# A change to a kernel

A Trainium2 kernel in Tile for eight cores. Each change is traced through the code before it is run; then its result is given, and at the end why.

## The inputs

From the reference program:

~~~python
kernel_name = 'mk_seq_preln_d2_jaxref_r4_616591'
~~~

The reference program's inputs, by name, type and shape, before any split over the cores:

~~~text
L0_attn_x: bfloat16 [4, 512, 1024]
L0_ffn_W_base: bfloat16 [1024, 1024]
L0_ffn_b_base: bfloat16 [1024]
L0_ffn_W_gate: bfloat16 [8, 1024]
L0_ffn_A: bfloat16 [8, 16, 1024]
L0_ffn_B: bfloat16 [8, 1024, 16]
L1_attn_wq_a: bfloat16 [256, 1024]
L1_attn_q_a_ln_w: bfloat16 [256]
L1_attn_wq_b: bfloat16 [4096, 256]
L1_attn_wkv_a: bfloat16 [128, 1024]
L1_attn_kv_a_ln_w: bfloat16 [64]
L1_attn_wkv_b: bfloat16 [6144, 64]
L1_attn_wo: bfloat16 [1024, 4096]
L1_ffn_W: bfloat16 [1024, 1024]
L1_ffn_b: bfloat16 [1024]
L1_ffn_A: bfloat16 [8, 16, 1024]
L1_ffn_B: bfloat16 [8, 1024, 16]
L1_ffn_router_W: bfloat16 [8, 1024]
L1_ffn_router_b: bfloat16 [8]
~~~

## The kernel

This version passes the check below.

~~~python
import contextlib
import math
import ml_dtypes
import numpy as np
import concourse.bass as bass
from concourse import mybir
from concourse.libnrt import PhysicalAddress
from concourse.replica_groups import get_dma_mask_from_physical, logical_to_physical_core_id
BF = mybir.dt.bfloat16
FH = mybir.dt.float16
F32 = mybir.dt.float32
I32 = mybir.dt.int32
ACT = mybir.ActivationFunctionType
ALU = mybir.AluOpType
AX = mybir.AxisListType
C4 = 11
GROUP = [list(range(8))]
SM_SCALE = 128 ** -0.5 * (0.1 * math.log(128.0) + 1.0) ** 2
W8 = ("core_a", "core_b", "hbm")
def input_shard_spec():
    return {
        "L0_ffn_W_base": (W8, None),
        "L0_ffn_W_gate": (None, W8),
        "L0_ffn_A": (None, None, W8),
        "L0_ffn_B": (None, W8, None),
        "L1_attn_wq_a": (None, W8),
        "L1_attn_wkv_a": (None, W8),
        "L1_attn_wq_b": (W8, None),
        "L1_attn_wkv_b": (W8, None),
        "L1_attn_wo": (None, W8),
        "L1_ffn_W": (W8, None),
        "L1_ffn_A": (None, None, W8),
        "L1_ffn_B": (None, W8, None),
        "L1_ffn_router_W": (None, W8),
    }
def _rope_tables():
    dim, base, factor = 64, 10000.0, 128.0
    def corr(r):
        return dim * math.log(2048 / (r * 2 * math.pi)) / (2 * math.log(base))
    low = max(math.floor(corr(32.0)), 0)
    high = min(math.ceil(corr(1.0)), dim - 1)
    hi = high + 0.001 if low == high else float(high)
    ramp = np.clip((np.arange(dim // 2, dtype=np.float32) - low) / (hi - low), 0.0, 1.0)
    keep = 1.0 - ramp
    extra = 1.0 / base ** (np.arange(0, dim, 2, dtype=np.float32) / dim)
    inv = extra / factor * (1.0 - keep) + extra * keep
    fr = np.outer(np.arange(512, dtype=np.float32), inv)
    emb = np.concatenate([fr, fr], -1)
    return np.cos(emb).astype(np.float32), np.sin(emb).astype(np.float32)
def _tables():
    p = np.arange(128)
    pairs = [(n, m) for n in range(4) for m in range(n, 4)]
    selg = np.zeros((128, 10, 64), np.float32)
    for k, (n, m) in enumerate(pairs):
        for lh in range(2):
            for c in {n * 4 + m, m * 4 + n}:
                selg[lh * 64:(lh + 1) * 64, k, lh * 32 + c] = 1.0
    perm = np.zeros((64, 64), np.float32)
    for j in range(32):
        perm[2 * j, j] = 1.0
        perm[2 * j + 1, j + 32] = 1.0
    rot = np.concatenate([-perm[:, 32:], perm[:, :32]], 1)
    pm = np.zeros((128, 192), np.float32)
    pm[:64, :64] = np.eye(64)
    pm[64:, 64:128] = perm
    pm[64:, 128:] = rot
    cb = np.concatenate([np.eye(128), pm, selg.reshape(128, 640)], 1).astype(ml_dtypes.bfloat16)
    m64 = np.zeros((128, 4, 16), np.float32)
    par = np.zeros((128, 128), np.float32)
    for i in range(128):
        h, q = i // 16, i % 16
        m64[i, h // 2, q] = 1.0
        par[i, (h % 2) * 64:(h % 2) * 64 + 64] = 1.0
    selr = np.zeros((128, 16), np.float32)
    selr[p, p % 16] = 1.0
    ch = np.concatenate([np.eye(128), m64.reshape(128, 64), par, selr], 1).astype(np.float16)
    pair = np.zeros((128, 128), np.float32)
    pair[p, p % 64] = 0.5
    pair[p, p % 64 + 64] = 0.5
    i2 = np.zeros((128, 2), np.float32)
    i2[:2] = np.eye(2)
    cf = np.concatenate([pair, i2], 1).astype(np.float32)
    cos, sin = _rope_tables()
    pf = np.zeros((8, 128, 386), np.float32)
    mk = np.zeros((8, 128, 128), np.float32)
    q = p % 16
    for r in range(8):
        pos = np.tile(8 * np.arange(64) + r, 2)
        pf[r, :64, 0:128] = 1.0
        pf[r, 64:, 0:128] = cos[pos].T
        pf[r, :64, 128:256] = sin[pos].T
        pf[r, 64:, 128:256] = sin[pos].T
        pf[r, :, 256:320] = cos[pos]
        pf[r, :, 320:384] = sin[pos]
        inr = ((pos >= 179) & (pos < 511)).astype(np.float32)
        for n2 in range(2):
            pf[r, n2 * 64:(n2 + 1) * 64, 384 + n2] = inr[:64]
        for rk in range(8):
            for ck in range(16):
                bad = (ck > q) | ((ck == q) & (rk > r))
                mk[r, :, rk * 16 + ck] = np.where(bad, 1e30, 0.0)
    return cb, ch, cf, pf, mk.astype(ml_dtypes.bfloat16)
def kernel(tc, ins, outs):
    nc = tc.nc
    out = outs[0]
    pid = nc.partition_id()
    cb_np, ch_np, cf_np, pf_np, mk_np = _tables()
    cb_d, ch_d, cf_d = nc.inline_tensor(cb_np, "tab_cb"), nc.inline_tensor(ch_np, "tab_ch"), nc.inline_tensor(cf_np, "tab_cf")
    pf_d, mk_d = nc.inline_tensor(pf_np, "tab_pf"), nc.inline_tensor(mk_np, "tab_mk")
    V, S, G, T = nc.vector, nc.scalar, nc.gpsimd, nc.tensor
    def bc(ap, shape):
        return ap.to_broadcast(shape)
    with tc.sbuf_pool(name="keep", bufs=1) as kp, tc.psum_pool(name="ps", bufs=2) as ps, \
            tc.sbuf_pool(name="wk", bufs=2) as wk:
        def ps_s():
            return ps.tile([128, 512], F32, name="s", tag="s", bufs=3)
        def ps_a(shape, dt):
            return ps.tile(shape, dt, name="a", tag="a")
        def ps_o(shape, dt=F32):
            return ps.tile(shape, dt, name="o", tag="o", bufs=1)
        def ps_f(shape, dt=F32):
            return ps.tile(shape, dt, name="f", tag="f", bufs=2)
        def c4(dt, cols, name):
            return wk.tile([128, cols], dt, name=name, tag="c4", bufs=C4)
        gr = kp.tile([128, 1024], FH, name="gr")
        w0 = kp.tile([128, 8, 1288], BF, name="w0")
        qa = kp.tile([128, 8, 448], BF, name="qa")
        wq = kp.tile([128, 8, 2, 768], FH, name="wq")
        wov = kp.tile([128, 8, 2, 1024], FH, name="wov")
        w1 = kp.tile([128, 8, 1288], BF, name="w1")
        kall = kp.tile([128, 2, 8, 128], FH, name="kall")
        rall = kp.tile([2, 2, 8, 8], F32, name="rall")
        e16 = kp.tile([128, 8192], BF, name="e16")
        won = e16[:, 0:4096].rearrange("p (b v) -> p b v", b=8)
        woT = e16[:, 4096:8192].rearrange("p (h d) -> p h d", h=4)
        yall = [e16[:].rearrange("p (r d) -> p r d", r=8),
                wq[:].rearrange("p r a f -> p (r a f)")[:, 0:8192].bitcast(BF).rearrange("p (r d) -> p r d", r=8)]
        kp2 = [gr[:].rearrange("p (a k) -> p a k", a=8), w0[:].rearrange("p r f -> p (r f)")[:, 4096:5120].bitcast(FH).rearrange("p (a k) -> p a k", a=8)]
        oT = w0[:].rearrange("p r f -> p (r f)")[:, 0:4096].bitcast(FH).rearrange("p (t h k) -> p t h k", t=2, h=16)
        cb = kp.tile([128, 960], BF, name="cb")
        ch = kp.tile([128, 336], FH, name="ch")
        cf = kp.tile([128, 130], F32, name="cf")
        pf = kp.tile([128, 386], F32, name="pf")
        mk = kp.tile([128, 128], BF, name="mk")
        x = kp.tile([128, 2, 1024], F32, name="x")
        idb, pmx, selg = cb[:, 0:128], cb[:, 128:320], cb[:, 320:960].rearrange("p (k c) -> p k c", k=10)
        idh, m64, par = ch[:, 0:128], ch[:, 128:192], ch[:, 192:320]
        selr, pairm, id2 = ch[:, 320:336], cf[:, 0:128], cf[0:2, 128:130]
        cosq, sinq, cosk, sink = pf[:, 0:128], pf[:, 128:256], pf[:, 256:320], pf[:, 320:384]
        def rsqrt(dst, src, eps, k):
            q_ = wk.tile([128, 4, 4], F32, name="rsq", bufs=6)
            v, y, a, z = (q_[:, j, 0:k] for j in range(4))
            V.tensor_scalar(v, src, eps, 256.0, op0=ALU.add, op1=ALU.mult)
            V.tensor_scalar(y.bitcast(I32), v.bitcast(I32), -0.5, 1597463007.0, op0=ALU.mult, op1=ALU.add)
            for src_, dst_, cst in ((y, z, 3.0), (z, dst, 12.0)):
                if k == 1:
                    V.scalar_tensor_tensor(a, v, src_, src_, op0=ALU.mult, op1=ALU.mult)
                else:
                    V.tensor_tensor(a, v, src_, op=ALU.mult)
                    V.tensor_tensor(a, a, src_, op=ALU.mult)
                V.scalar_tensor_tensor(dst_, a, cst, src_, op0=ALU.subtract, op1=ALU.mult)
        with tc.collective(replica_groups=GROUP, sems=14,
                           shared_outs=[t[:] for t in (gr, w0, qa, wq, wov, w1, kall, rall, e16)]) as cc:
            sems = list(cc.sems)
            def bcast(k, dst, src, pat):
                inc = cc.remote_dma_broadcast_einops(dst, src, remote_sem=sems[k], repeat=pat)
                cc.wait_inc(sems[k], inc, acquire=[dst])
            xA = c4(BF, 2048, "xA")[:].rearrange("p (n l) -> p n l", n=4)
            xB = c4(BF, 2048, "xB")[:].rearrange("p (t l) -> p t l", t=2)
            xv = ins["L0_attn_x"].rearrange("b (c r) l -> r c b l", r=8)[bass.ds(pid, 1)].rearrange("o c b l -> (o c) b l")
            for lh in range(2):
                (nc.sync, nc.scalar)[lh].dma_start(out=xA[lh * 64:(lh + 1) * 64], in_=xv[:, :, lh * 512:(lh + 1) * 512])
            warm = kp.tile([1, 1], F32, name="warm")
            G.memset(warm[:], 0.0)
            S.activation(warm[:], warm[:], ACT.Exp)
            nc.sync.dma_start(out=cf[:], in_=cf_d[:, :])
            nc.sync.dma_start(out=cb[:], in_=cb_d[:, :])
            nc.sync.dma_start(out=ch[:], in_=ch_d[:, :])
            n0 = c4(BF, 1664, "n0")
            n1 = c4(BF, 1536, "n1")
            n2_ = c4(BF, 2048, "n2")
            W0n, A0n, B0n, qan, kan = n0[:, 0:1024], n0[:, 1024:1152], n0[:, 1152:1280], n0[:, 1280:1536], n0[:, 1536:1664]
            W1n, A1n, B1n, gn = n1[:, 0:1024], n1[:, 1024:1152], n1[:, 1152:1280], n1[0:8, 1280:1536]
            qbn, qrhs, wvn = n2_[:, 0:1024], n2_[:, 1024:1792], n2_[:, 1792:2048]
            qan, gn = qan.rearrange("p (b d) -> p b d", b=2), gn.rearrange("p (b d) -> p b d", b=2)
            qbn, qrhs, wvn = qbn.rearrange("p (h d) -> p h d", h=4), qrhs.rearrange("p (h d) -> p h d", h=4), wvn.rearrange("p (h d) -> p h d", h=4)
            nc.sync.dma_start(out=W0n, in_=ins["L0_ffn_W_base"][:, :])
            nc.sync.dma_start(out=A0n, in_=ins["L0_ffn_A"].rearrange("e r d -> (e r) d"))
            nc.sync.dma_start(out=gn[:, 0], in_=ins["L0_ffn_W_gate"][:, :])
            nc.sync.dma_start(out=gn[:, 1], in_=ins["L1_ffn_router_W"][:, :])
            xvt = xv.rearrange("c (t n) l -> c n t l", n=2)
            for k in range(2):
                nc.sync.dma_start(out=xB[k * 64:(k + 1) * 64], in_=xvt[:, k])
            G.memset(qrhs, 0.0)
            wkvb = ins["L1_attn_wkv_b"].rearrange("(h p) d -> p h d", p=192)
            nc.sync.dma_start(out=qrhs[0:64, :, 0:64], in_=wkvb[0:64])
            nc.sync.dma_start(out=wvn, in_=wkvb[64:192])
            qw16 = kp.tile([128, 2], BF, name="qw16")
            nc.sync.dma_start(out=qw16[:], in_=ins["L1_attn_q_a_ln_w"].rearrange("(b p) -> p b", p=128))
            nc.sync.dma_start(out=won, in_=ins["L1_attn_wo"].rearrange("(b p) v -> p b v", p=128))
            bia = kp.tile([1, 2, 1024], BF, name="bia")
            nc.sync.dma_start(out=bia[:, 0], in_=ins["L0_ffn_b_base"][:].unsqueeze(0))
            nc.sync.dma_start(out=bia[:, 1], in_=ins["L1_ffn_b"][:].unsqueeze(0))
            nc.sync.dma_start(out=pf[:], in_=pf_d[bass.ds(pid, 1)].rearrange("o p f -> (o p) f"))
            nc.sync.dma_start(out=mk[:], in_=mk_d[bass.ds(pid, 1)].rearrange("o p f -> (o p) f"))
            kw16 = kp.tile([128, 64], BF, name="kw16")
            nc.sync.dma_start(out=kw16[:], in_=ins["L1_attn_kv_a_ln_w"][:].unsqueeze(0).to_broadcast([128, 64]))
            rb16 = kp.tile([2, 8], BF, name="rb16")
            nc.sync.dma_start(out=rb16[:], in_=ins["L1_ffn_router_b"][:].unsqueeze(0).to_broadcast([2, 8]))
            nc.sync.dma_start(out=W1n, in_=ins["L1_ffn_W"][:, :])
            nc.sync.dma_start(out=A1n, in_=ins["L1_ffn_A"].rearrange("e r d -> (e r) d"))
            nc.sync.dma_start(out=B1n.rearrange("p (e r) -> p e r", e=8), in_=ins["L1_ffn_B"].rearrange("e o r -> o e r"))
            rb8 = kp.tile([2, 8], F32, name="rb8")
            G.tensor_scalar(rb8[:], rb16[:], 0.125, None, op0=ALU.mult)
            win = kp.tile([128, 2], FH, name="win")
            G.tensor_copy(win[:], pf[:, 384:386])
            for h in range(4):
                G.tensor_copy(qrhs[64:128, h, 64:192], pmx[64:128, 64:192])
            ones = kp.tile([1, 128], BF, name="ones")
            G.memset(ones[:], 1.0)
            lhz = kall[:].rearrange("p t r k -> p (t r k)")[:, 0:512]
            V.memset(lhz, 0.0)
            def keep_warm(n, src):
                pz = ps_s()
                for _ in range(n):
                    T.matmul(pz[:], src[:, 0:128], src, start=True, stop=True, skip_group_check=True)
            keep_warm(12, lhz)
            ET = mybir.EngineType
            whole = contextlib.ExitStack()
            whole.enter_context(tc.manual_schedule(engines={ET.Pool}))
            early = contextlib.ExitStack()
            early.enter_context(tc.manual_schedule(engines={ET.PE}))
            st = wk.tile([128, 4, 6], F32, name="st", bufs=1)
            mv = wk.tile([128, 4, 2], F32, name="mv", bufs=1)
            me = wk.tile([128, 4, 2], F32, name="me", bufs=1)
            jk = wk.tile([128, 512], FH, name="jk", tag="pp", bufs=4)
            for n in (2, 3):
                S.activation(jk[:], xA[:, n], ACT.Identity, scale=1.0 / 512, accum_out=me[:, n, 0:1])
                S.activation(jk[:], xA[:, n], ACT.Square, scale=512.0 ** -0.5, accum_out=me[:, n, 1:2])
            nc.scalar.dma_start(out=B0n.rearrange("p (e r) -> p e r", e=8), in_=ins["L0_ffn_B"].rearrange("e o r -> o e r"))
            nc.scalar.dma_start(out=qan, in_=ins["L1_attn_wq_a"].rearrange("(b p) d -> p b d", p=128))
            nc.scalar.dma_start(out=kan, in_=ins["L1_attn_wkv_a"][:, :])
            nc.scalar.dma_start(out=qbn, in_=ins["L1_attn_wq_b"].rearrange("(h p) d -> p h d", p=128))
            for n in range(2):
                V.bn_stats(st[:, n], xA[:, n])
                V.bn_aggr(mv[:, n], st[:, n])
            V.tensor_copy(me[:, 0:2, 0], mv[:, 0:2, 0])
            V.tensor_tensor(me[:, 0:2, 1], mv[:, 0:2, 0], mv[:, 0:2, 0], op=ALU.mult)
            V.tensor_tensor(me[:, 0:2, 1], me[:, 0:2, 1], mv[:, 0:2, 1], op=ALU.add)
            pst = ps_o([128, 8])
            T.matmul(pst[:], pairm, me[:].rearrange("p n k -> p (n k)"), start=True, stop=True)
            keep_warm(7, cb[:, 320:832])
            mr = wk.tile([128, 4, 2], F32, name="mr", bufs=1)
            V.tensor_copy(mr[:], pst[:].rearrange("p (n k) -> p n k", k=2))
            m2 = wk.tile([128, 4], F32, name="m2", bufs=1)
            V.tensor_tensor(m2[:], mr[:, :, 0], mr[:, :, 0], op=ALU.mult)
            V.tensor_tensor(m2[:], mr[:, :, 1], m2[:], op=ALU.subtract)
            rsqrt(mr[:, :, 1], m2[:], 1e-5, 4)
            V.scalar_tensor_tensor(m2[:], mr[:, :, 0], -1.0, mr[:, :, 1], op0=ALU.mult, op1=ALU.mult)
            hA = c4(FH, 2048, "hA")[:].rearrange("p (n l) -> p n l", n=4)
            psg = ps_o([64, 512])
            prods = []
            for n in range(3, -1, -1):
                w = 4 - n
                if n < 2:
                    S.activation(hA[:, n], xA[:, n], ACT.Identity, scale=mr[:, n, 1:2], bias=m2[:, n:n + 1])
                else:
                    V.tensor_scalar(hA[:, n], xA[:, n], mr[:, n, 0:1], mr[:, n, 1:2], op0=ALU.subtract, op1=ALU.mult)
                prod = c4(FH, 2048, "prod")[:].rearrange("p (j l) -> p j l", j=4)
                for j0 in range(0, w, 2):
                    j1 = min(j0 + 2, w) if n == 0 else w
                    if j0 < 2 or n == 0:
                        (G if n == 3 else V).tensor_tensor(prod[:, j0:j1], bc(hA[:, n:n + 1], [128, j1 - j0, 512]), hA[:, n + j0:n + j1], op=ALU.mult)
                base = sum(4 - j for j in range(n))
                prods.append([(selg[:, base + j], prod[:, j]) for j in range(w)])
            early.close()
            early.enter_context(tc.manual_schedule(engines={ET.PE, ET.DVE, ET.Activation}))
            mms = prods[1] + prods[2] + prods[0] + prods[3]
            for k, (sel_, prod_) in enumerate(mms):
                T.matmul(psg[:], sel_, prod_, start=(k == 0), stop=(k == 9))
            gs = wk.tile([128, 1024], FH, name="gs", tag="pp", bufs=4)
            for lh in range(2):
                S.activation(gs[0:16, lh * 512:(lh + 1) * 512], psg[lh * 32:lh * 32 + 16], ACT.Copy, scale=512.0 ** -0.5)
            bcast(0, gr[:], gs[0:16, :], "R p f -> S (R p) f")
            hT = c4(FH, 2048, "hT")[:].rearrange("p (a j n c) -> p a j n c", a=2, j=4, n=4)
            for j in range(4):
                pt = ps_a([128, 4, 2, 64], FH)
                for n in range(4):
                    T.transpose(pt[:, n].rearrange("p a c -> p (a c)"), hA[:, n, j * 128:(j + 1) * 128], idh)
                S.copy(hT[:, :, j].rearrange("p a n c -> p n a c"), pt[:])
            s1 = c4(BF, 1288, "s1")
            pt = ps_a([128, 1024], BF)
            for b in range(8):
                T.transpose(pt[:, b * 128:(b + 1) * 128], W0n[:, b * 128:(b + 1) * 128], idb)
            S.copy(s1[:, 0:1024], pt[:])
            pt = ps_a([128, 1024], BF)
            T.transpose(pt[:, 0:128], B0n, idb)
            T.transpose(pt[:, 128:256], A0n, idb)
            T.transpose(pt[:, 256:264], gn[:, 0], idb[0:8, 0:8])
            T.transpose(pt[:, 264:272], gn[:, 1], idb[0:8, 0:8])
            V.tensor_copy(s1[:, 1024:1288], pt[:, 0:264])
            bcast(1, w0[:], s1[:, 0:1288], "R p f -> S p R f")
            s5 = c4(BF, 1288, "s5")
            V.tensor_copy(s5[:, 1280:1288], pt[:, 264:272])
            s2 = c4(BF, 448, "s2")
            pt = ps_a([128, 1024], BF)
            for b in range(2):
                T.transpose(pt[:, b * 128:(b + 1) * 128], qan[:, b], idb)
            S.copy(s2[:, 0:256], pt[:, 0:256])
            pk = ps_a([128, 192], F32)
            T.matmul(pk[:], kan, pmx, start=True, stop=True)
            V.tensor_copy(s2[:, 256:448], pk[:])
            bcast(2, qa[:], s2[:], "R p f -> S p R f")
            qw = kp.tile([128, 2], F32, name="qw")
            V.tensor_scalar(qw[:], qw16[:], -SM_SCALE, None, op0=ALU.mult)
            def prep_wq():
                s3 = c4(FH, 1536, "s3")[:].rearrange("p (a f) -> p a f", a=2)
                for lb in range(2):
                    pq, pr_ = ps_s(), ps_a([128, 256], F32)
                    for h in range(4):
                        lw = qbn[:, h, lb * 128:(lb + 1) * 128]
                        T.matmul(pq[:, h * 128:(h + 1) * 128], lw, qrhs[:, h, 0:128], start=True, stop=True)
                        T.matmul(pr_[:, h * 64:64 + h * 64], lw, qrhs[:, h, 128:192], start=True, stop=True)
                    S.activation(s3[:, lb, 0:512], pq[:], ACT.Copy, scale=qw[:, lb:lb + 1])
                    S.activation(s3[:, lb, 512:768], pr_[:], ACT.Copy, scale=qw[:, lb:lb + 1])
                bcast(3, wq[:], s3, "R p a f -> S p R a f")
            s4_, WT = [], {}
            def prep_wov_t(h, copy=True):
                pt = WT[h] = (ps_f if h < 2 else ps_a)([128, 1024], BF)
                for b in range(8):
                    T.transpose(pt[:, b * 128:(b + 1) * 128], won[:, b, h * 128:(h + 1) * 128], idb)
                if copy:
                    prep_wov_c(h)
            def prep_wov_c(h):
                S.copy(woT[:, h], WT[h][:])
            def prep_wov_m(pr, *halves):
                if pr == 0:
                    s4_.append(c4(FH, 2048, "s4")[:].rearrange("p (a f) -> p a f", a=2))
                for half in halves:
                    po = ps_f([128, 512])
                    for hh in range(2):
                        T.matmul(po[hh * 64:(hh + 1) * 64, :], wvn[:, pr * 2 + hh],
                                 woT[:, pr * 2 + hh, half * 512:(half + 1) * 512], start=True, stop=True)
                    S.copy(s4_[0][:, pr, half * 512:(half + 1) * 512], po[:])
            def prep_w1():
                pt = ps_a([128, 1024], BF)
                for b in range(8):
                    T.transpose(pt[:, b * 128:(b + 1) * 128], W1n[:, b * 128:(b + 1) * 128], idb)
                S.copy(s5[:, 0:1024], pt[:])
                pt = ps_a([128, 1024], BF)
                T.transpose(pt[:, 0:128], B1n, idb)
                T.transpose(pt[:, 128:256], A1n, idb)
                V.tensor_copy(s5[:, 1024:1280], pt[:, 0:256])
            pg = ps_o([128, 8, 16])
            for b in range(8):
                T.matmul(pg[:, b], gr[:, b * 128:(b + 1) * 128], selr, start=True, stop=True)
            gv = pg[:].rearrange("p b (m n) -> p b n m", m=4)
            mx = wk.tile([128, 8, 4], F32, name="mx", bufs=1)
            V.tensor_reduce(mx[:], gv, axis=AX.X, op=ALU.max)
            e = wk.tile([128, 2, 8, 16], F32, name="e", bufs=1)
            em = lambda k: e[:, k].rearrange("p b (m n) -> p b m n", m=4)
            en = lambda k: e[:, k].rearrange("p b (m n) -> p b n m", m=4)
            V.tensor_tensor(em(0), pg[:].rearrange("p b (m n) -> p b m n", m=4), bc(mx[:].unsqueeze(2), [128, 8, 4, 4]), op=ALU.subtract)
            S.activation(e[:, 0], e[:, 0], ACT.Exp)
            prep_wq()
            se = wk.tile([128, 8, 4], F32, name="se", bufs=1)
            V.tensor_reduce(se[:], en(0), axis=AX.X, op=ALU.add)
            V.reciprocal(se[:], se[:])
            V.tensor_tensor(em(1), em(0), bc(se[:].unsqueeze(2), [128, 8, 4, 4]), op=ALU.mult)
            V.tensor_scalar(e[:, 1, :, 0:16:5], e[:, 1, :, 0:16:5], 1.0, None, op0=ALU.add)
            P2 = wk.tile([128, 8, 16, 2], FH, name="P2", bufs=1)
            for d in range(2):
                V.tensor_copy(P2[:, :, :, d], e[:, 1])
            prep_wov_t(0)
            prep_wov_t(1)
            hTv = hT.rearrange("p a j n c -> p (a j) n c")
            st0 = [wk.tile([128, 2, 6], F32, name="lnst", bufs=4) for _ in range(2)]
            PM = []
            for b in range(8):
                if b % 4 == 0:
                    PM.append([ps_s() if b == 0 else ps_f([128, 512]) for t in range(2)])
                    for t in range(2):
                        T.matmul(PM[-1][t][:], idb, xB[:, t, b * 128:b * 128 + 512], start=True, stop=False, skip_group_check=True)
                bb, pm_ = b % 4, PM[b // 4]
                tmp = wk.tile([128, 1024], FH, name="tmp", tag="pp", bufs=4)
                (G if b == 3 else V).tensor_tensor(tmp[:].rearrange("p (m n c d) -> p (m n) c d", m=4, n=4, d=2).rearrange("p (m n) c d -> p m n (c d)", m=4).rearrange("p m n (c d) -> p m n c d", d=2),
                                bc(P2[:, b].rearrange("p (m n) d -> p m n d", m=4).unsqueeze(3), [128, 4, 4, 32, 2]),
                                bc(hTv[:, b].unsqueeze(2), [128, 4, 4, 64]).rearrange("p m n (c d) -> p m n c d", d=2), op=ALU.mult)
                tv = tmp[:].rearrange("p (m t k) -> p m t k", m=4, t=2)
                for t in range(2):
                    for m in range(4):
                        T.matmul(pm_[t][:, bb * 128:(bb + 1) * 128], tv[:, m, t], idh, start=False, stop=(m == 3), skip_group_check=True)
            def msg_out(t, b2):
                V.bn_stats(st0[t][:, b2], PM[b2][t][:])
                S.copy(x[:, t, b2 * 512:(b2 + 1) * 512], PM[b2][t][:])
            prep_wov_t(2, False)
            prep_wov_t(3, False)
            keep_warm(7, cb[:, 320:832])
            msg_out(0, 0)
            prep_wov_c(2)
            msg_out(0, 1)
            prep_wov_c(3)
            def norm_stats(ts, s_):
                k_ = len(ts)
                mv_ = wk.tile([128, 4, 2], F32, name="lnmv", bufs=4)
                for j, t in enumerate(ts):
                    V.bn_aggr(mv_[:, j * 2:j * 2 + 2, 0], s_[t][:])
                rsqrt(mv_[:, 0:k_, 1], mv_[:, 1:k_ * 2:2, 0], 1e-5, k_)
                V.scalar_tensor_tensor(mv_[:, 2:2 + k_, 1], mv_[:, 0:k_ * 2:2, 0], -1.0, mv_[:, 0:k_, 1], op0=ALU.mult, op1=ALU.mult)
                return [(mv_[:, j * 2:j * 2 + 1, 0], mv_[:, j:j + 1, 1], mv_[:, 2 + j:3 + j, 1]) for j in range(k_)]
            def norm_apply(t, sc):
                lt = c4(FH, 2048, "lnh")
                S.activation(lt[:, 640:1024], x[:, t, 640:1024], ACT.Identity, scale=sc[1], bias=sc[2])
                V.tensor_scalar(lt[:, 0:640], x[:, t, 0:640], sc[0], sc[1], op0=ALU.subtract, op1=ALU.mult)
                return lt
            def transpose_h(h_, hT_):
                p0, p1 = ps_a([128, 5, 128], FH), ps_a([128, 3, 128], FH)
                for b_ in range(8):
                    T.transpose(p0[:, b_] if b_ < 5 else p1[:, b_ - 5], h_[:, b_ * 128:(b_ + 1) * 128], idh)
                V.tensor_copy(hT_[:, 0:5], p0[:])
                S.copy(hT_[:, 5:8], p1[:])
            def layer_norm_b(lt):
                h_, hT_ = lt[:, 0:1024], lt[:, 1024:2048].rearrange("p (b k) -> p b k", b=8)
                transpose_h(h_, hT_)
                return hT_
            st_ = {}
            def ffn0_gate(t, h1):
                pl = ps_o([128, 136])
                for b in range(8):
                    T.matmul(pl[:], h1[:, b], w0[:, b, 1152:1288], start=(b == 0), stop=(b == 7))
                st_[t] = [pl]
            def ffn0_route(t):
                pl, = st_[t]
                lg = wk.tile([128, 4, 8], F32, name="lg", bufs=4)
                lg0, m8, ge, rw = (lg[:, j] for j in range(4))
                V.tensor_copy(lg0, pl[:, 128:136])
                V.max(m8, lg0)
                V.tensor_scalar(ge, lg0, m8[:, 1:2], None, op0=ALU.is_ge)
                V.tensor_scalar(lg0, lg0, m8[:, 0:1], None, op0=ALU.subtract)
                S.activation(lg0, lg0, ACT.Exp)
                V.tensor_tensor(rw, lg0, ge, op=ALU.mult)
                sm = wk.tile([128, 1], F32, name="sm", bufs=4)
                V.tensor_reduce(sm[:], rw, axis=AX.X, op=ALU.add)
                V.reciprocal(sm[:], sm[:])
                V.tensor_scalar(rw, rw, sm[:], None, op0=ALU.mult)
                tw = wk.tile([128, 2, 128], FH, name="tw")
                V.tensor_tensor(tw[:, 0].rearrange("p (e r) -> p e r", e=8), pl[:, 0:128].rearrange("p (e r) -> p e r", e=8),
                                bc(rw.unsqueeze(2), [128, 8, 16]), op=ALU.mult)
                st_[t] = [tw]
            F0 = {}
            def ffn0_base(t, half, b0, b1, h1):
                if b0 == 0:
                    F0[t, half] = ps_s()
                    T.matmul(F0[t, half][:], ones[:], bia[:, 0, half * 512:(half + 1) * 512], start=True, stop=False)
                for b in range(b0, b1):
                    T.matmul(F0[t, half][:], h1[:, b], w0[:, half * 4:half * 4 + 4, b * 128:(b + 1) * 128], start=False, stop=False)
            def ffn0_mix(t):
                tw, = st_[t]
                pt = ps_a([128, 128], FH)
                T.transpose(pt[:], tw[:, 0], idh)
                S.copy(tw[:, 1], pt[:])
            def ffn0_lora(t, half):
                T.matmul(F0[t, half][:], st_[t][0][:, 1], w0[:, half * 4:half * 4 + 4, 1024:1152], start=False, stop=True)
            def ffn0_out(t, half):
                hs = slice(half * 512, (half + 1) * 512)
                V.tensor_tensor(x[:, t, hs], F0[t, half][:], x[:, t, hs], op=ALU.add)
                V.bn_stats(st1[t][:, half], x[:, t, hs])
            def lat_mm(h2):
                pl = ps_f([128, 448])
                for b in range(8):
                    T.matmul(pl[:], h2[:, b], qa[:, b], start=(b == 0), stop=(b == 7))
                return pl
            def lat_a(t, pl):
                k1 = wk.tile([128, 2, 64], F32, name="k1", bufs=1)
                V.tensor_tensor(k1[:, 0], pl[:, 320:384], cosk, op=ALU.mult)
                V.tensor_tensor(k1[:, 1], pl[:, 384:448], sink, op=ALU.mult)
                ss = wk.tile([128, 4], F32, name="ss")
                sj = wk.tile([128, 256], FH, name="sj", bufs=1)
                S.activation(sj[:, 0:64], pl[:, 256:320], ACT.Square, scale=1.0 / 8, accum_out=ss[:, 0:1])
                S.activation(sj[:], pl[:, 0:256], ACT.Square, scale=1.0 / 16, accum_out=ss[:, 1:2])
                nat = wk.tile([128, 384], FH, name="nat", bufs=1)
                V.tensor_tensor(nat[:, 64:128], k1[:, 0], k1[:, 1], op=ALU.add)
                rsqrt(ss[:, 2:4], ss[:, 0:2], 1e-6, 2)
                V.scalar_tensor_tensor(nat[:, 0:64], pl[:, 256:320], ss[:, 2:3], kw16[:], op0=ALU.mult, op1=ALU.mult)
                S.activation(nat[:, 128:384], pl[:, 0:256], ACT.Copy, scale=ss[:, 3:4])
                st_[2 + t] = nat
            LK = {}
            def send_keys(t):
                bcast(6 + t, kall[:, t], LK[t][:, 0], "R p f -> S p R f")
            def lat_b(t):
                nat = st_[2 + t]
                lat = wk.tile([128, 3, 128], FH, name="lat")
                pk_, pt = ps_o([128, 128], FH), ps_a([128, 2, 128], FH)
                T.transpose(pk_[:], nat[:, 0:128], idh)
                V.tensor_copy(lat[:, 0], pk_[:])
                LK[t] = lat
                if t == 0:
                    send_keys(0)
                for j in range(2):
                    T.transpose(pt[:, j], nat[:, (j + 1) * 128:(j + 2) * 128], idh)
                S.copy(lat[:, 1:3], pt[:])
                return lat[:, 1:3]
            def queries(t, hg, ql):
                qt = c4(FH, 2048, "qt")
                q = qt[:, 0:1024].rearrange("p (a h q) -> p h a q", a=8, h=8)
                t2 = qt[:, 1024:1536]
                v = lambda ap, n: ap.rearrange("p (h a q) -> p h a q", h=n, a=8)
                b4 = lambda ap, n: bc(ap.rearrange("p (a q) -> p a q", a=8).unsqueeze(1), [128, n, 8, 16])
                hold = {}
                def main_pe(rr):
                    pq = hold[rr] = ps_f([128, 512])
                    for h in range(4):
                        for lb in range(2):
                            T.matmul(pq[:, h * 128:(h + 1) * 128], wq[:, hg * 2 + rr, lb, h * 128:(h + 1) * 128], ql[:, lb], start=(lb == 0), stop=(lb == 1))
                def main_v(rr):
                    V.tensor_tensor(q[:, rr * 4:rr * 4 + 4], v(hold[rr][:], 4), b4(cosq, 4), op=ALU.mult)
                def rot_pe():
                    pq = hold[2] = ps_f([128, 512])
                    for k in range(4):
                        for lb in range(2):
                            T.matmul(pq[:, k * 128:(k + 1) * 128], wq[:, hg * 2 + k // 2, lb, 512 + k % 2 * 128:640 + k % 2 * 128], ql[:, lb], start=(lb == 0), stop=(lb == 1))
                def rot_v():
                    V.tensor_tensor(v(t2, 4), v(hold[2][:], 4), b4(sinq, 4), op=ALU.mult)
                def add(rr):
                    for k in range(2):
                        dst = q[64:128, rr * 4 + k:rr * 4 + 4:2]
                        (G if k else V).tensor_tensor(dst, dst, v(t2[k * 64:(k + 1) * 64, rr * 256:(rr + 1) * 256], 2), op=ALU.add)
                chunks = [[lambda: rot_pe()],
                          [lambda: main_pe(0), lambda: rot_v()],
                          [lambda: main_pe(1), lambda: main_v(0), lambda: add(0)],
                          [lambda: main_v(1), lambda: add(1)]]
                return qt[:, 0:1024].rearrange("p (a k) -> p a k", a=8), chunks
            def values_zero():
                ve = c4(FH, 1536, "veo")[:].rearrange("p (a f) -> p a f", a=8)
                G.memset(ve[:, :, 0:64], 0.0)
                G.memset(ve[:, :, 128:192], 0.0)
                return ve
            def keys(t):
                V.tensor_copy(kp2[t].rearrange("p a (r c) -> p a r c", r=8), kall[:, t].rearrange("p r (a c) -> p a r c", a=8))
            def values(t, ve):
                pv_ = ps_a([128, 8, 64], FH)
                for a in range(8):
                    T.transpose(pv_[:, a], kp2[t][0:64, a], idh[0:64, 0:64])
                V.tensor_copy(ve[:, :, 64:128], pv_[:])
                return ve
            class Unit:
                pass
            blocks = [(t, hg) for t in range(2) for hg in range(4)]
            units = []
            for t, hg in blocks:
                for i in range(4):
                    for n in range(2):
                        u = Unit()
                        u.t, u.hg, u.i, u.n, u.w, u.k = t, hg, i, n, 128 * (i + 1), len(units)
                        units.append(u)
            def st_S(u):
                u.s = ps_s()
                T.matmul(u.s[:, 0:u.w], Q[u.t, u.hg][:, u.n * 4 + u.i], kp2[u.t][:, u.n * 4:u.n * 4 + u.i + 1].rearrange("p a k -> p (a k)"),
                         start=True, stop=False, skip_group_check=True)
                T.matmul(u.s[:, u.w - 128:u.w], idb, mk[:], start=False, stop=True, skip_group_check=True)
            def st_M(u):
                u.mn = wk.tile([128, 1], F32, name="mn", bufs=4)
                V.tensor_reduce(u.mn[:], u.s[:, 0:u.w], axis=AX.X, op=ALU.min)
            def st_E(u):
                if u.i == 0 and u.n == 0:
                    RS[u.t, u.hg] = wk.tile([128, 2, 4], F32, name="rs", bufs=3)
                u.pp = wk.tile([128, 2, 512], FH, name="pp", tag="pp", bufs=4)
                S.activation(u.pp[:, 0, 0:u.w], u.s[:, 0:u.w], ACT.Exp, scale=-1.0, bias=u.mn[:], accum_out=RS[u.t, u.hg][:, u.n, u.i:u.i + 1])
            def st_X(u):
                u.pt = ps_a([128, 4, 128], FH)
                for j in range(u.i + 1):
                    T.transpose(u.pt[:, j], u.pp[:, 0, j * 128:(j + 1) * 128], idh)
            def st_C(u):
                (V.tensor_copy if u.k % 4 == 3 else S.copy)(u.pp[:, 1, 0:u.w], u.pt[:, 0:u.i + 1].rearrange("p j k -> p (j k)"))
            def st_O(u):
                if u.i == 0 and u.n == 0:
                    PO[u.t, u.hg] = ps_o([128, 2, 4, 4, 16])
                po = PO[u.t, u.hg]
                pe = u.pp[:, 1].rearrange("p (j h e q) -> p j e h q", j=4, e=2, q=16)
                for j in range(u.i + 1):
                    T.matmul(po[:, u.n, u.i], VE[u.t][:, u.n * 4 + j, 64:192], pe[:, j, 0], start=(j == 0), stop=False, skip_group_check=True)
                    T.matmul(po[:, u.n, u.i], VE[u.t][:, u.n * 4 + j, 0:128], pe[:, j, 1], start=False, stop=(j == u.i), skip_group_check=True)
            def finish(t, hg, last=False):
                rs, hold = RS[t, hg], {}
                def a():
                    nb = hold["nb"] = c4(FH, 2048, "nb")
                    V.reciprocal(rs[:], rs[:])
                    G.tensor_tensor(nb[:, 0:512].rearrange("p (a k) -> p a k", a=8), bc(m64.unsqueeze(1), [128, 8, 64]),
                                    bc(rs[:].rearrange("p n i -> p (n i)").unsqueeze(2), [128, 8, 64]), op=ALU.mult)
                    S.copy(nb[:, 1024:2048].bitcast(F32), PO[t, hg][:].rearrange("p n i h q -> p (n i h q)"))
                def b():
                    pn = hold["pn"] = ps_a([128, 512], F32)
                    T.matmul(pn[:], par, hold["nb"][:, 0:512], start=True, stop=True)
                def c():
                    V.tensor_tensor(oT[:, t, hg * 4:hg * 4 + 4].rearrange("p h (a q) -> p a h q", a=8),
                                    hold["nb"][:, 1024:2048].bitcast(F32).rearrange("p (a h q) -> p a h q", a=8, h=4),
                                    hold["pn"][:].rearrange("p (a h q) -> p a h q", a=8, h=4), op=ALU.mult)
                def a_last():
                    nb = hold["nb"] = c4(FH, 2048, "nb")
                    V.reciprocal(rs[:], rs[:])
                    V.tensor_tensor(nb[:, 0:512].rearrange("p (a k) -> p a k", a=8), bc(m64.unsqueeze(1), [128, 8, 64]),
                                    bc(rs[:].rearrange("p n i -> p (n i)").unsqueeze(2), [128, 8, 64]), op=ALU.mult)
                def b_last():
                    b()
                    S.copy(hold["nb"][:, 1024:2048].bitcast(F32), hold["pn"][:])
                def c_last():
                    V.tensor_tensor(oT[:, t, hg * 4:hg * 4 + 4].rearrange("p h (a q) -> p a h q", a=8),
                                    PO[t, hg][:].rearrange("p n i h q -> p (n i) h q"),
                                    hold["nb"][:, 1024:2048].bitcast(F32).rearrange("p (a h q) -> p a h q", a=8, h=4), op=ALU.mult)
                return (a_last, b_last, c_last) if last else (a, b, c)
            PW = {}
            def project(t, p0, p1):
                for half in range(2):
                    hs = slice(half * 512, (half + 1) * 512)
                    if p0 == 0:
                        PW[t, half] = ps_f([128, 512])
                    pw = PW[t, half]
                    for g in range(p0, p1, 4):
                        for pr in range(g, g + 4):
                            T.matmul(pw[:], oT[:, t, pr], wov[:, pr // 2, pr % 2, hs], start=(pr == 0), stop=(pr == 15))
                        yield
                    if p1 == 16:
                        if half == 0:
                            PW[t, "st"] = wk.tile([128, 2, 6], F32, name="lnst", bufs=4)
                        V.tensor_tensor(x[:, t, hs], pw[:], x[:, t, hs], op=ALU.add)
                        V.bn_stats(PW[t, "st"][:, half], x[:, t, hs])
                        yield
            F = {}
            def ffn1_norm(t):
                lt = norm_apply(t, norm_stats((0,), [PW[t, "st"]])[0])
                h_, h3 = lt[:, 0:1024], lt[:, 1024:2048].rearrange("p (b k) -> p b k", b=8)
                F[t] = {"h": h_, "h3": h3}
            def ffn1_router(t, between=lambda: None):
                h_ = F[t]["h"]
                pq = ps_a([128, 8, 2], F32)
                for b in range(8):
                    T.matmul(pq[:, b], h_[:, b * 128:(b + 1) * 128], win[:], start=True, stop=True)
                qm = wk.tile([128, 8, 2], BF, name="qm", bufs=2)
                qm2 = wk.tile([128, 8, 2], BF, name="qm2", bufs=2)
                V.tensor_copy(qm[:], pq[:])
                V.tensor_tensor(qm2[:], pq[:], qm[:], op=ALU.subtract)
                between()
                keep_warm(1, cb[:, 320:832])
                pr_ = ps_a([2, 8], F32)
                for k_, q_ in enumerate((qm, qm2)):
                    for b in range(8):
                        T.matmul(pr_[:], q_[:, b], w1[:, b, 1280:1288], start=(k_ == 0 and b == 0), stop=(k_ == 1 and b == 7))
                rsd = wk.tile([2, 8], F32, name="rsd")
                V.scalar_tensor_tensor(rsd[:], pr_[:], -1.0 / 332, rb8[:], op0=ALU.mult, op1=ALU.subtract)
                F[t]["rsd"] = rsd
            def ffn1_send(t):
                bcast(8 + t, rall[:, t], F[t]["rsd"][:], "R p f -> S p R f")
            def ffn1_transpose(t):
                h_, h3 = F[t]["h"], F[t]["h3"]
                transpose_h(h_, h3)
            def ffn1_lowrank(t):
                ptt = ps_a([128, 128], F32)
                for b in range(8):
                    T.matmul(ptt[:], w1[:, b, 1152:1280], F[t]["h3"][:, b], start=(b == 0), stop=(b == 7))
                tS = F[t]["tS"] = wk.tile([128, 128], F32, name="tS", bufs=2)
                S.copy(tS[:], ptt[:])
            def ffn1_base(t, half, tile_=None, b0=0, b1=8):
                if b0 == 0:
                    F[t][half] = tile_
                    T.matmul(tile_[:], ones[:], bia[:, 1, half * 512:(half + 1) * 512], start=True, stop=False)
                o_ = F[t][half]
                for b in range(b0, b1):
                    T.matmul(o_[:], F[t]["h3"][:, b], w1[:, half * 4:half * 4 + 4, b * 128:(b + 1) * 128], start=False, stop=False)
            def ffn1_route(t):
                rl = wk.tile([2, 12], F32, name="rl")
                V.tensor_reduce(rl[:, 0:8], rall[:, t].rearrange("p r e -> p e r"), axis=AX.X, op=ALU.add)
                V.tensor_reduce(rl[:, 8:9], rl[:, 0:8], axis=AX.X, op=ALU.min)
                S.activation(rl[:, 0:8], rl[:, 0:8], ACT.Exp, scale=-1.0, bias=rl[:, 8:9], accum_out=rl[:, 9:10])
                V.reciprocal(rl[:, 9:10], rl[:, 9:10])
                rx = wk.tile([2, 8, 16], F32, name="rx")
                V.tensor_scalar(rx[:], bc(rl[:, 0:8].unsqueeze(2), [2, 8, 16]), rl[:, 9:10], 2.0, op0=ALU.mult, op1=ALU.mult)
                prw = ps_a([128, 2], F32)
                T.matmul(prw[:], rx[:].rearrange("p e r -> p (e r)"), id2, start=True, stop=True)
                tT = F[t]["tT"] = wk.tile([128, 2, 64], FH, name="tT")
                V.tensor_tensor(tT[:], F[t]["tS"][:].rearrange("p (n c) -> p n c", n=2), bc(prw[:].unsqueeze(2), [128, 2, 64]), op=ALU.mult)
            def ffn1_lora(t, half):
                T.matmul(F[t][half][:], F[t]["tT"][:].rearrange("p n c -> p (n c)"), w1[:, half * 4:half * 4 + 4, 1024:1152], start=False, stop=True)
            def ffn1_out(t, half):
                F[t]["y"] = yall[t][:, 0]
                hs = slice(half * 512, (half + 1) * 512)
                if t == 0 and half == 0:
                    yc = c4(F32, 512, "yc")[:]
                    S.copy(yc, F[t][half][:])
                    G.tensor_tensor(F[t]["y"][:, hs], yc, x[:, t, hs], op=ALU.add)
                    return
                V.tensor_tensor(F[t]["y"][:, hs], F[t][half][:], x[:, t, hs], op=ALU.add)
            ov = out.rearrange("(t n) (c r) d -> t n c r d", n=2, r=8)
            def send(k, t, y, hs):
                for arm in tc.SwitchCoreId([mybir.EngineType.Pool], n=128):
                    rank = arm.logical % 8
                    phys = [logical_to_physical_core_id(arm.logical - rank + r, arm.node_id_4) for r in range(8)]
                    masks = [get_dma_mask_from_physical(p_, phys[0]) for p_ in phys]
                    dst = PhysicalAddress.from_phys(phys[0], node_id=arm.node_id_4)
                    if rank == 0:
                        cc.wait_inc(sems[k], sum(m.bit_count() for m in masks[1:]), acquire=[yall[t][:, 1:8, hs]])
                    else:
                        cc.remote_dma(yall[t][:, rank, hs], y[:, hs], remote_sem=sems[k], pid=dst.pnc, routing_id=dst.rid, dma_engine_mask=masks[rank])
            def store(t, half):
                hs = slice(half * 512, (half + 1) * 512)
                send(10 + t * 2 + half, t, F[t]["y"], hs)
                with tc.If(pid == 0):
                    for n in range(2):
                        nc.sync.dma_start(out=ov[t, n, :, :, hs], in_=yall[t][n * 64:(n + 1) * 64, :, hs])
            early.close()
            st1 = [wk.tile([128, 2, 6], F32, name="lnst", bufs=4) for _ in range(2)]
            Q, VE, PO, RS = {}, {}, {}, {}
            ql = []
            with tc.manual_schedule(engines={ET.PE, ET.DVE, ET.Activation}):
                ha = norm_apply(0, norm_stats((0,), st0)[0])
                msg_out(1, 0)
                h1 = [layer_norm_b(ha)]
                keep_warm(1, cb[:, 320:832])
                msg_out(1, 1)
                ffn0_gate(0, h1[0])
                ffn0_route(0)
                ffn0_base(0, 0, 0, 8, h1[0])
                ffn0_mix(0)
                hb = norm_apply(1, norm_stats((1,), st0)[0])
                ffn0_base(0, 1, 0, 2, h1[0])
                ffn0_lora(0, 0)
                ffn0_out(0, 0)
                ffn0_base(0, 1, 2, 8, h1[0])
                ffn0_lora(0, 1)
                h1.append(layer_norm_b(hb))
                ffn0_out(0, 1)
                ffn0_gate(1, h1[1])
                prep_wov_m(0, 0, 1)
                prep_wov_m(1, 0)
                ha = norm_apply(0, norm_stats((0,), st1)[0])
                prep_wov_m(1, 1)
                ffn0_base(1, 0, 0, 8, h1[1])
                h2 = layer_norm_b(ha)
                pl0 = lat_mm(h2)
                ffn0_route(1)
                ffn0_base(1, 1, 0, 8, h1[1])
                lat_a(0, pl0)
                ffn0_mix(1)
                ve0 = values_zero()
                ql.append(lat_b(0))
                bcast(4, wov[:], s4_[0], "R p a f -> S p R a f")
                ffn0_lora(1, 0)
                ffn0_lora(1, 1)
                Q[0, 0], ch_ = queries(0, 0, ql[0])
                ch_[0][0]()
                ffn0_out(1, 0)
                for c_ in ch_[1:]:
                    for f in c_:
                        f()
                keys(0)
            with contextlib.nullcontext():
                work = {k: [] for k in range(-2, 80)}
                for b, (t, hg) in enumerate(blocks[1:]):
                    nxt, ch_ = None, None
                    def start(t=t, hg=hg, b=b):
                        Q[t, hg], ch2 = queries(t, hg, ql[t])
                        for j, c_ in enumerate(ch2):
                            work[b * 8 + 2 + j] += c_
                    work[b * 8 + 1].append(start)
                def second():
                    lt = norm_apply(1, norm_stats((1,), st1)[0])
                    yield
                    hT_ = layer_norm_b(lt)
                    yield
                    lat_a(1, lat_mm(hT_))
                    yield
                    yield
                    ql.append(lat_b(1))
                    for _ in range(3):
                        yield
                    send_keys(1)
                gen2 = second()
                for k in range(1, 18, 2):
                    work[k].append(lambda: next(gen2, None))
                work[-2].append(lambda: VE.__setitem__(0, values(0, ve0)))
                work[-1].append(lambda: ffn0_out(1, 1))
                work[4].append(prep_w1)
                work[12].append(lambda: bcast(5, w1[:], s5[:, 0:1288], "R p f -> S p R f"))
                work[23].append(lambda: (keys(1), VE.__setitem__(1, values(1, values_zero()))))
                def chain():
                    yield from project(0, 0, 16)
                    ffn1_norm(0)
                    yield
                    yield
                    ffn1_router(0)
                    yield
                    ffn1_transpose(0)
                    yield
                    ffn1_lowrank(0)
                    yield
                    yield
                    ffn1_send(0)
                    for _ in range(6):
                        yield
                    ffn1_route(0)
                    yield
                    while True:
                        if step[0] < 57:
                            yield
                        else:
                            break
                    yield from project(1, 0, 12)
                step = [0]
                gen = chain()
                for k in range(34, 64):
                    work[k].append(lambda: next(gen, None))
                hand = contextlib.ExitStack()
                hand.enter_context(tc.manual_schedule(engines={ET.PE, ET.DVE, ET.Activation}))
                for k in range(-2, 64):
                    if k == 2:
                        hand.close()
                        hand2 = contextlib.ExitStack()
                        hand2.enter_context(tc.manual_schedule(engines={ET.Activation}))
                    if k == 63:
                        hand2.close()
                    step[0] = k
                    if 0 <= k + 2 < 64:
                        st_S(units[k + 2])
                        st_M(units[k + 2])
                    if 0 <= k + 1 < 64:
                        st_E(units[k + 1])
                    if 0 <= k < 64:
                        st_X(units[k])
                        st_C(units[k])
                    if 0 <= k - 1 < 64:
                        st_O(units[k - 1])
                        if (k - 1) % 8 == 7:
                            a, b, c = finish(*blocks[(k - 1) // 8])
                            a()
                            work[k + 1].append(b)
                            work[k + 2].append(c)
                    for f in work.get(k, []):
                        f()
                step[0] = 64
                for _ in gen:
                    pass
                a, b, c = finish(*blocks[7], last=True)
                a()
                b()
                st_O(units[63])
            with tc.manual_schedule(engines={ET.PE, ET.DVE, ET.Activation}):
                ffn1_base(0, 0, ps_s(), 0, 3)
                c()
                for _ in project(1, 12, 16):
                    pass
                ffn1_base(0, 0, None, 3, 8)
                ffn1_lora(0, 0)
                ffn1_out(0, 0)
                store(0, 0)
                ffn1_base(0, 1, ps_s())
                ffn1_lora(0, 1)
                ffn1_norm(1)
                ffn1_router(1, lambda: ffn1_transpose(1))
                ffn1_send(1)
                ffn1_out(0, 1)
                store(0, 1)
                ffn1_base(1, 0, ps_f([128, 512]), 0, 2)
                ffn1_lowrank(1)
                ffn1_base(1, 0, None, 2, 6)
                ffn1_route(1)
                ffn1_base(1, 0, None, 6, 8)
                ffn1_base(1, 1, ps_f([128, 512]), 0, 1)
                ffn1_lora(1, 0)
                ffn1_out(1, 0)
                store(1, 0)
                ffn1_base(1, 1, None, 1, 8)
                ffn1_lora(1, 1)
                ffn1_out(1, 1)
                store(1, 1)
            whole.close()
~~~

## The check

Each version is built for the chip and then run in the instruction-level simulator with its race detector on. The run must end, and the outputs must be finite and agree with the reference within bounds. A version can fail by a data race, a semaphore race, a deadlock, NaN or inf, wrong values, a read of memory that it has not written, or a refusal by the build. The simulator fills memory that was never written with NaN and refuses most reads of bytes that still belong to an earlier tile. Tile gives a tile its slot at its first write; tiles of one tag take their slots in the order in which the code first writes them, while other ready work may be reordered; a deadlock over slots is found when the kernel is built.

## Change 1, to the kernel above

~~~diff
--- before.py
+++ after.py
@@ -814,7 +814,7 @@
                     if k == 2:
                         hand.close()
                         hand2 = contextlib.ExitStack()
-                        hand2.enter_context(tc.manual_schedule(engines={ET.Activation}))
+                        hand2.enter_context(tc.manual_schedule(engines={ET.DVE, ET.Activation}))
                     if k == 63:
                         hand2.close()
                     step[0] = k
~~~

### Trace

1. The diff has one hunk: `hand2` changes from `engines={ET.Activation}` to `engines={ET.DVE, ET.Activation}`. It spans k = 2 to 62, closing at k == 63. Over that span VectorE instructions keep their written order, as ScalarE already does; Pool stays fixed under `whole`, and PE stays free. No buffer, shape, index, semaphore or tag size changes. The tags whose waits can now block VectorE are the PSUM ones (`s` 3, `a` 2, `o` 1, `f` 2) and the `c4`, `pp`, `mn` and `rs` tags.

2. Operand legality and first writers: every VectorE instruction is the same as before, with the same operands and names. Nothing new is read, so there is no new unwritten-memory or hardware-rule exposure.

3. Tag `s`. Does fixed order exceed three slots? At step k the code writes `st_S(units[k + 2])`, then `st_M` of the same unit, then `st_E(units[k + 1])`. At k = 2, unit 4 is written while unit 3 awaits its Exp; unit 2 was read at step 1. Two tiles are live, so three slots suffice. A `keep_warm` tile has no reader and frees after its matmuls. This tag holds no VectorE cycle.

4. Tag `a`. `finish` runs at k = 8, 16, and so on; `b` goes to `work[k + 1]` and `c` to `work[k + 2]`. For the first block, `pn` is written in `work[9]` and read first in `work[10]`, because `c` was appended at step 8, before `start` appended `rot_pe` at step 9. Between them only `st_X(units[10])` takes a slot, read by `st_C` at once. Two slots suffice there.

5. Tag `o`, one slot. Its users in this span are `PO[u.t, u.hg] = ps_o([128, 2, 4, 4, 16])` and, in `lat_b`, `pk_ = ps_o([128, 128], FH)`. Where does `lat_b(1)` fall? `gen2` advances at k = 1, 3, 5, 7, 9, and so on. The trips give: k = 1 `norm_apply`; k = 3 `layer_norm_b`; k = 5 `lat_a`; k = 7 only the second bare `yield`; k = 9 `ql.append(lat_b(1))`.

6. At k = 9, before the work list, `st_O(units[8])` runs. Unit 8 is block (0, 1) with i = 0, n = 0, so `PO[0, 1]` is created and first written there. Its slot came from `PO[0, 0]`, freed by the `S.copy` in `a()` at k = 8. `pk_` is therefore written after `PO[0, 1]` in the code, and must wait for its release.

7. When is `PO[0, 1]` released? Its last writer is `st_O(units[15])`, and its reader is the `S.copy(nb..., PO[t, hg])` in `a()`, both at k = 16. Unit 15 needs `st_C`, `st_E` and `st_M(units[15])`; that last instruction is a VectorE reduce written at k = 13.

8. What does VectorE do meanwhile? In `work[9]` the code writes `V.tensor_copy(lat[:, 0], pk_[:])`. Next among unit instructions, at k = 10, comes `st_M(units[12])`. With VectorE free, the copy can be put off past units 12 to 15, so `pk_` takes the slot after k = 16. PE freedom likewise lets `T.transpose(pk_[:], nat[:, 0:128], idh)` be put off.

9. With VectorE fixed, the copy must precede `st_M(units[12])`. The copy needs the transpose; the transpose needs the `o` slot; the slot needs the `S.copy` at k = 16; that needs `st_O(units[12])` through `st_O(units[15])`; those need exponentials whose bias is `u.mn` from `st_M(units[12])` onward. That reduce stands behind the copy, so the cycle closes.

10. Could PE escape by writing `pk_` before `PO[0, 1]`? Tiles of one tag are first written in code order, so PE's freedom does not swap them. Could unit 12's minimum come from elsewhere? `st_M` is always `V.tensor_reduce`. The Trainium skill's VectorE page describes no second path, and its TensorE page calls ScalarE and VectorE queues strict FIFO, so issue order cannot be overtaken at run time either.

11. Remaining places: `keys(1)` at k = 23 waits for the broadcast sent at k = 15, and lies beyond the stall. The later `project` and `ffn1_*` work is never reached.

12. The cycle over the single `o` slot does not depend on timing and is met at scheduling, before anything runs. A race or wrong value has no chance to appear first. The forecast is a slot deadlock found by the build.

Verdict before the run: it deadlocks (chance of passing: 5 in 100).

### Result

The version deadlocked.

~~~text
concourse.bass_interp.DeadlockException: Deadlock detected!
Tile o_1099 (needed by I-1101, InstMatmult from kernel.py::494) is waiting for a slot of tag 'o' (without tag= or offset=, a tile's tag is its name) of pool 'ps' (bufs=1); all of that tag's slots are held by o_1094.
Tile f_1174 (needed by I-1175, InstMatmult from kernel.py::514) is waiting for a slot of tag 'f' (without tag= or offset=, a tile's tag is its name) of pool 'ps' (bufs=2); all of that tag's slots are held by f_1122, f_1146.
Tile s_1186 (needed by I-1187, InstMatmult from kernel.py::558) is waiting for a slot of tag 's' (without tag= or offset=, a tile's tag is its name) of pool 'ps' (bufs=3); all of that tag's slots are held by s_1108, s_1131, s_1156.
If the tiles on a line above must be live at the same time, raise bufs= for their tag or give some of them another tag.
Core 0, ins I-1102, InstTensorCopy from kernel.py::495 deadlocked waiting for instruction I-1101, InstMatmult from kernel.py::494 to complete in instruction I-1102
Core 0, ins I-1112, InstTensorReduce from kernel.py::563 deadlocked waiting for instruction I-1102, InstTensorCopy from kernel.py::495 to start in instruction I-1112
Core 0, ins I-1121, InstTensorTensor from kernel.py::595 deadlocked waiting for instruction I-1112, InstTensorReduce from kernel.py::563 to start in instruction I-1121
Core 0, ins I-1135, InstTensorReduce from kernel.py::563 deadlocked waiting for instruction I-1121, InstTensorTensor from kernel.py::595 to start in instruction I-1135
Core 0, ins I-1135, InstTensorReduce from kernel.py::563 deadlocked waiting for instruction I-1112, InstTensorReduce from kernel.py::563 to start in instruction I-1135
Core 0, ins I-1137, InstActivation from kernel.py::568 deadlocked waiting for instruction I-1112, InstTensorReduce from kernel.py::563 to complete in instruction I-1137
[cut]
~~~

## Trying a fix

Step 9 found it: `o_1099` is `pk_` of `lat_b(1)`, `o_1094` is `PO[0, 1]`, I-1101 is the transpose, I-1102 the VectorE copy that heads the queue, and I-1112 a reduce behind it. `pk_` needs a slot outside `o`; tag `f` is empty at k = 9.

~~~diff
--- before.py
+++ after.py
@@ -491,5 +491,5 @@
                 nat = st_[2 + t]
                 lat = wk.tile([128, 3, 128], FH, name="lat")
-                pk_, pt = ps_o([128, 128], FH), ps_a([128, 2, 128], FH)
+                pk_, pt = ps_f([128, 128], FH), ps_a([128, 2, 128], FH)
                 T.transpose(pk_[:], nat[:, 0:128], idh)
                 V.tensor_copy(lat[:, 0], pk_[:])
~~~

Both `f` tiles before `pk_` are read by k = 5, and the next is `rot_pe` at k = 10, so the copy no longer needs `PO[0, 1]`. The two slots and PSUM total stay as they are. At k = 35 `main_pe(0)` waits for `rot_v` beside `PW[0, 0]`, but `rot_v` needs nothing later. The remaining risk is a fault after k = 9 that the stall hid; the counts of tags `a`, `s`, `pp` and `c4` show none. Chance of passing: 88 in 100.

The patched version passed the check.

The run confirms that the wait on tag `o` was the whole fault for the check; the patched version was not run on a chip. The patch cures the fault and keeps the change whole. It also moves the first `pk_`, from `lat_b(0)`, to tag `f`, which the message did not ask for. It gives up some freedom in `f`: the next `rot_pe` tile is first written after `pk_`. Tag `a` might do as well.

## Why change 1 failed

The rule that decides the case comes from the code and the message: one slot, asked for by a transpose whose reader, a VectorE copy, is fixed ahead of the work which frees that slot. In the passing kernel the same lines stand, but VectorE was free there, so the minima could go ahead of the copy and `PO[0, 1]` could drain first.

On a chip. The build stops while the instructions are being ordered, so no program exists and nothing reaches a chip.

The trace in hindsight. Step 1's list of tags whose waits can block VectorE is incomplete: in this span VectorE also writes `k1` and `nat` (one slot each), `lat` and `rsq`, among others; the omission did not change the forecast. Steps 5 to 9 decided it, and they hold: the message shows the slot wait on tag `o` and a reduce waiting for the copy to start. It also settles step 10's question: the free PE found no way out. Step 3's finding on tag `s` stands, since the full `s` tag follows from the stalled reduces, and the patched version passed with its three slots. Its pass also shows that step 11's places beyond the stall, `keys(1)` and the later `project` and `ffn1_*` work, hold no second fault for the check.

To carry over. When a change fixes one more engine's order, check each tag whose slots can all be held at once: find any instruction on that engine that needs one of them, itself or through an instruction that it waits for, and see whether the release of a slot depends on a later instruction of the same engine.
